# A change to a kernel

A Trainium2 kernel in raw Bass. Each change is traced through the code before it is run; then its result is given, and at the end why.

## The inputs

From the reference program:

~~~python
kernel_name = 'mk_gnn_resnorm_d1_gnn_r16_65e711'
~~~

The reference program's inputs, by name, type and shape:

~~~text
x: float32 [3125, 128]
src: int32 [100000]
dst: int32 [100000]
L0_gnn_ln1_g: float32 [2, 128]
L0_gnn_ln1_b: float32 [2, 128]
L0_gnn_Wl: float32 [2, 128, 256]
L0_gnn_bl: float32 [2, 256]
L0_gnn_Wr: float32 [2, 128, 256]
L0_gnn_br: float32 [2, 256]
L0_gnn_att: float32 [2, 2, 128]
L0_gnn_gat_b: float32 [2, 256]
L0_gnn_proj_W: float32 [2, 256, 128]
L0_gnn_proj_b: float32 [2, 128]
L0_gnn_ln2_g: float32 [2, 128]
L0_gnn_ln2_b: float32 [2, 128]
L0_gnn_W1: float32 [2, 128, 512]
L0_gnn_b1: float32 [2, 512]
L0_gnn_W2: float32 [2, 512, 128]
L0_gnn_b2: float32 [2, 128]
~~~

## The kernel

This version passes the check below. Parts that the changes do not touch are left out, as marked.

~~~python
from contextlib import ExitStack
import concourse.bass as bass
from concourse import mybir
F32 = mybir.dt.float32
BF16 = mybir.dt.bfloat16
I32 = mybir.dt.int32
I16 = mybir.dt.int16
ALU = mybir.AluOpType
ACT = mybir.ActivationFunctionType
AX = mybir.AxisListType.X
P = 128
N, D, H, L, MLP, E = 3125, 128, 2, 2, 512, 100000
HD = H * D
EPS = 1e-5
SLOPE = 0.2
K = 2
UE = K * P
NU = -(-E // UE)
UJ = -(-NU // P)
ULAST = E - (NU - 1) * UE
W = 32
S = 16
HW = H * W
NB = -(-N // W)
NT = -(-N // P)
NP = NT * P
M = 2
ROWS = 20
TILE = 16
NO = -(-(NU + 1) // M)
RING = 16
RELS = 4
TJ = -(-E // (P * P))
EFULL = (TJ - 1) * P * P
ETILES = (E - EFULL) // P
EREST = E - EFULL - ETILES * P
RC = D + 2
PAD = 1 << 13
BIG = 2.0 ** 100
TOP = 2.0 ** 96
SLOTS = 32
TRASH = SLOTS
DRIFT = 32
REST_ROWS = N - (NT - 1) * P
PIECES = -(-P // REST_ROWS)
LAST_WIN = (N - 1) // S - 1
LOST_SLOT = (LAST_WIN + 1) % SLOTS
LOST = (LAST_WIN - SLOTS + 1) // 8 + 1
CUBE = 0.044715
ROOT = 0.7978845608028654
UT = 5
assert NT % UT == 0 and N * UE == 8 * E and RING * 8 == P and K == 2 and RING % M == 0 and ROWS % M == 0 and NU % M == 1
def gnn(nc, x, src, dst, ln1_g, ln1_b, Wl, bl, Wr, br, att, gat_b, proj_W, proj_b, ln2_g, ln2_b, W1, b1,
        W2, b2, out):
    tables = [nc.dram_tensor(f"table{i}", (NP + P, H * RC), F32, kind="Internal").ap() for i in range(L)]
    xr_splits = [nc.dram_tensor(f"xr_split{i}", (3 * (NP + P), HD), BF16, kind="Internal").ap() for i in range(L)]
    x_mid = nc.dram_tensor("x_mid", (NP + P, D), F32, kind="Internal").ap()
    rel_d = nc.dram_tensor("rel_d", (UJ * P * UE,), I16, kind="Internal").ap()
    cyc_d = nc.dram_tensor("cyc_d", (UJ * P * UE,), I16, kind="Internal").ap()
    with ExitStack() as ctx:
        def sb(name, shape, dt):
            return ctx.enter_context(nc.sbuf_tensor(name, shape, dt))
# ... lines 63 to 92 left out
        eps_t = sb("eps_t", [P, 1], F32)
        xs = sb("xs", [P, NT, P], F32)
        sums = sb("sums", [P, NT], F32)
        neg_mean = sb("neg_mean", [P, NT], F32)
        var = sb("var", [P, NT], F32)
        rstd = sb("rstd", [P, NT], F32)
        acc = sb("acc", [P, SLOTS + 1, D + 1], F32)
        psum_z = [ctx.enter_context(nc.psum_tensor(f"psum{i}", [P, 512], F32)) for i in range(8)]
        sems = []
        def end_phase():
            nums = sorted(q.num for q in sems)
            runs = [i for i in range(len(nums)) if i == 0 or nums[i] != nums[i - 1] + 1] + [len(nums)]
            for i, j in zip(runs, runs[1:]):
                nc.gpsimd.dma_reset(range(nums[i], nums[j - 1] + 1))
                nc.gpsimd.sem_clear(range(nums[i], nums[j - 1] + 1))
            nc.all_engine_barrier()
            sems.clear()
        names = [0]
        def scratch(build, *args):
            names[0] += 1
            with ExitStack() as inner:
                def sbi(name, shape, dt):
                    return inner.enter_context(nc.sbuf_tensor(f"{name}_{names[0]}", shape, dt))
                with ExitStack() as si:
                    def semi(name):
                        sems.append(si.enter_context(nc.semaphore(f"{name}_{names[0]}")))
                        return sems[-1]
                    build(nc, sbi, semi, psum_z, *args)
                    end_phase()
# ... lines 122 to 151 left out
def setup(nc, sb, sem, ps, wts, given, g):
# ... lines 153 to 188 left out
    first = sb("first", [P, NU], F32)
    last = sb("last", [P, NU], F32)
# ... lines 191 to 195 left out
    junk2 = sb("junk2", [P, NU], F32)
# ... lines 197 to 214 left out
    NFULL = N // P
    FU = NU // P
    LISTS = 16 * 5
    with nc.Block() as block:
# ... lines 219 to 250 left out
            def const(ins):
                n[0] += 1
                ins.then_inc(consts, 1)
                pool.wait_ge(consts, n[0])
# ... lines 255 to 294 left out
        CONSTS = 17 + (K + 1) * H
# ... lines 296 to 298 left out
            def link(ins):
                n[0] += 1
                ins.then_inc(chain, 1)
                v.wait_ge(chain, n[0])
# ... lines 303 to 328 left out
            v.tensor_reduce(g["sums"][:, :], xs[:, :, :], AX, ALU.add).then_inc(summed, 1)
# ... lines 330 to 390 left out
            def tick(k, at, turn):
                i = at(0)
                hold(act, squared, i)
                act.activation(ps[7][:, 0:D], tile(xs, i), ACT.Square, bias=g["neg_mean"][:, bass.ds(i, 1)],
                               accum_out=g["var"][:, bass.ds(i, 1)]).then_inc(squared, 1)
# ... lines 396 to 413 left out
def hold(eng, semaphore, value, gate=None):
    if isinstance(value, int) and value <= 0:
        return
    eng.wait_ge(semaphore, value)
    if gate is not None:
        eng.sem_inc(gate)
def tiles(eng, tick, lo, tail):
    for k in range(2 * UT):
        tick(k % UT, lambda c, k=k: k + c, k // UT)
    with eng.Fori(2, NT // UT) as g:
        r = {c: eng.snap(g * UT + c) for c in range(lo, UT + 1)}
        for k in range(UT):
            tick(k, lambda c, k=k: r[k + c], g)
    for k in range(tail):
        tick(k, lambda c, k=k: NT + k + c, NT // UT)
def has(i, lag):
    return not isinstance(i, int) or 0 <= i - lag < NT
def tile(ap, i):
    return ap[:, bass.ds(i, 1), :].rearrange("p a d -> p (a d)")
def row_bc(ap, n):
    return ap.unsqueeze(2).to_broadcast([ap.shape[0], ap.shape[1], n])
def load_weights(sp, w, given, layer, done):
    l1 = slice(layer, layer + 1)
    def column(i, name):
        return w["gcol"][:, i:i + 1], given[name][l1].rearrange("l f -> f l")
# ... lines 439 to 457 left out
        sp.dma_start(to, of, allow_slow_non_contiguous=True).then_inc(done, 16)
# ... lines 459 to 491 left out
    xs, neg_mean, rstd = s["xs"], s["neg_mean"], s["rstd"]
# ... lines 493 to 498 left out
            def tick(k, at, turn):
                i = at(0)
                if has(i, 3):
                    hold(sp, row_ready, at(-2), gate)
                    sp.dma_start(s["tables"][0][bass.ds(at(-3) * P, P), :],
                                 row[:, (k - 3) % UT, :, :].rearrange("p h c -> p (h c)")
                                 ).then_inc(row_out[(k - 3) % UT], 16)
                if has(i, 5):
                    hold(sp, split_ready, at(-4), gate)
                    sp.dma_start(s["xr_splits"][0][bass.ds(at(-5) * (3 * P), 3 * P), :
                                               ].rearrange("(n q) c -> n (q c)", q=3),
                                 split[:, k, :, :].rearrange("p q c -> p (q c)")).then_inc(split_out[k], 16)
# ... lines 511 to 541 left out
            def link(ins):
                n[0] += 1
                ins.then_inc(chain, 1)
                v.wait_ge(chain, n[0])
# ... lines 546 to 618 left out
def reset_state(pool, s, state):
    pool.memset(s["step"][:, :], 0.0).then_inc(state, 1)
    pool.memset(s["count"][:, :], 0.0).then_inc(state, 1)
    pool.tensor_copy(s["win_col"][:, :], s["win_col0"][:, :]).then_inc(state, 1)
    pool.tensor_copy(s["at_x"][:, :], s["at_x0"][:, :]).then_inc(state, 1)
    pool.tensor_copy(s["at_s"][:, :], s["at_s0"][:, :]).then_inc(state, 1)
    pool.tensor_copy(s["at_a"][:, :], s["at_a0"][:, :]).then_inc(state, 1)
    pool.wait_ge(state, 6)
def reset_tables(v, s, layer, state, moved):
    v.memset(s["fresh"][:, 0:1], TOP).then_inc(moved, 1)
    v.memset(s["acc"][:, 0, :], 0.0).then_inc(moved, 1)
    v.tensor_scalar(s["tab_x"][:, :], s["at_x0"][:, :], 3.0 * S, None, ALU.mult).then_inc(moved, 1)
    v.tensor_copy(s["tab_a"][:, :], s["at_a0"][:, :]).then_inc(moved, 1)
    v.tensor_copy(s["tab_s"][:, :], s["tab_s0"][:, :]).then_inc(moved, 1)
    v.wait_ge(state, 6)
    return make_dests(v, s, layer, moved, 5)
def begin_layer(nc, sb, sem, ps, s, layer):
    state = sem("state")
    moved = sem("moved")
    with nc.Block() as block:
        @block.gpsimd
        def _(pool):
            reset_state(pool, s, state)
        @block.vector
        def _(v):
            set_dests(v, s, layer, moved, reset_tables(v, s, layer, state, moved))
# ... lines 645 to 661 left out
def set_dests(v, s, layer, moved, n):
    v.wait_ge(moved, n)
    for q in range(PIECES if layer == L - 1 else 1):
        v.tensor_scalar(s["tab_d"][:, q, :], s["dest"][:, q, :], float(lost_row(layer)), None, ALU.add
                        ).then_inc(moved, 1)
        n += 1
    v.wait_ge(moved, n)
def lost_row(layer):
    return (NT - 1) * P if layer == L - 1 else NP
def of_step(w):
    return [u for u in range(w * M, w * M + M) if 0 <= u < NU]
def step_of(u):
    return u // M
def node_step(t):
    return min(step_of(t * TILE + 20), NO - 1) + 8
def edge_pass(nc, sb, sem, ps, wts, s, layer):
    last = layer == L - 1
# ... lines 679 to 704 left out
    xo_in = [sem(f"xo_in{i}") for i in range(2)]
# ... lines 706 to 710 left out
    an_turned = sem("an_turned")
    gt_ready = sem("gt_ready")
    proj_ready = sem("proj_ready")
    y_ready = sem("y_ready")
    x1_ready = sem("x1_ready")
    mean2_ready = sem("mean2_ready")
    var2_ready = sem("var2_ready")
    std2_ready = sem("std2_ready")
    rstd2_ready = sem("rstd2_ready")
    xn2_ready = sem("xn2_ready")
    xn2_turned = sem("xn2_turned")
    h2_ready = sem("h2_ready")
    up_ready = sem("up_ready")
    a_ready = sem("a_ready")
    sq_ready = sem("sq_ready")
    cub_ready = sem("cub_ready")
    arg_ready = sem("arg_ready")
    tanh_ready = sem("tanh_ready")
    gelu_ready = sem("gelu_ready")
    down_ready = sem("down_ready")
    z2_ready = sem("z2_ready")
    x2_ready = sem("x2_ready")
    mean1_ready = sem("mean1_ready")
    var1_ready = sem("var1_ready")
    std1_ready = sem("std1_ready")
    rstd1_ready = sem("rstd1_ready")
    xn1_ready = sem("xn1_ready")
    if last:
        x0_in = [sem(f"x0_in{i}") for i in range(2)]
        xe_ready = sem("xe_ready")
        y_out = [sem(f"y_out{i}") for i in range(2)]
    else:
        x2_out = [sem(f"x2_out{i}") for i in range(2)]
# ... lines 744 to 748 left out
        xrf_ready = sem("xrf_ready")
# ... lines 750 to 772 left out
    nm, acc = s["nm"], s["acc"]
    def two(name, shape, dt=F32):
        return [sb(f"{name}{i}", [P] + shape, dt) for i in range(2)]
    xo = two("xo", [D])
    stg = two("stg", [9, D + 1])
    rden = two("rden", [H, 1])
    an = two("an", [H, D])
    gT = two("gT", [H, P])
    y1 = sb("y1", [P, D], F32)
    x1 = two("x1", [D])
    sums = sb("sums", [P, 4], F32)
    mean = sb("mean", [P, 4], F32)
    var = sb("var", [P, 4], F32)
    std = sb("std", [P, 4], F32)
    rstd = sb("rstd", [P, 4], F32)
    spare = sb("spare", [P, 4], F32)
    junk1 = sb("junk1", [P, D], F32)
    junk2 = sb("junk2", [P, D], F32)
    xn2 = two("xn2", [D])
    h2 = two("h2", [P])
    am = two("am", [MLP])
    am2 = sb("am2", [P, MLP], F32)
    arg = two("arg", [MLP])
    ge = two("ge", [MLP // P, P])
    y2 = sb("y2", [P, D], F32)
    x2 = two("x2", [D])
    xn1 = two("xn1", [D])
    if last:
        x0 = two("x0", [D])
        xe = two("xe", [D])
    else:
        xe = x2
        h1 = two("h1", [P])
        row = two("row", [H, RC])
        dots = sb("dots", [P, H, D], F32)
        xrf = two("xrf", [HD])
        rest = two("rest", [HD])
        split = two("split", [3, HD], BF16)
    END = node_step(NT - 1) + 19
    def scores(g):
        return ps[2 + g % 2]
    TAIL = NO - 5
    def sum_bank(w):
        return ps[1] if w >= TAIL and (w - TAIL) % 2 == 0 else ps[5]
    def bank(t):
        return ps[6 + t % 2] if t < NT - 1 else ps[0]
    def col2(t):
        return 0 if t % 2 == 0 else 2
    def col1(t):
        return 3 if t % 2 == 0 else 1
    def nodes(i, at):
        return [t for t in range(NT) if node_step(t) + at == i]
    def place(u):
        return u % (4 * M)
    def ring(u):
        return u // M % (ROWS // M)
    with nc.Block() as block:
# ... lines 830 to 845 left out
        def _(sp):
            def rels(i):
                n = min(RELS, NU - i)
                c = i % RING // RELS
                hold(sp, z_ready, i + RELS - RING)
                sp.dma_start(relb[0:3 * W, RELS * c:RELS * c + n, :].rearrange("p k e -> p (k e)"),
                             s["rel_d"][i * UE:(i + n) * UE].partition_broadcast(3 * W)).then_inc(rel_in[c], 16)
                sp.dma_start(relb[3 * W:P, RELS * c:RELS * c + n, :].rearrange("p k e -> p (k e)"),
                             s["cyc_d"][i * UE:(i + n) * UE].partition_broadcast(W)).then_inc(rel_in[c], 16)
            def ranges(i):
                for u in of_step(i):
                    x = sp.value_load(s["tab_x"][0:1, u:u + 1], min_val=0, max_val=3 * S * (NP // S - 2))
                    hold(sp, z_ready, u - 4 * M + 1)
                    sp.dma_start(xrw[:, place(u), :], s["xr_splits"][layer][bass.ds(x, 3 * W), :]
                                 ).then_inc(xr_in[place(u)], 16)
# ... lines 861 to 864 left out
            for i in range(END):
                for u in range((i + 4) * M, (i + 5) * M):
                    if u % RELS == 0 and u < NU:
                        rels(u)
                ranges(i + 2)
                for t in nodes(i, -2):
                    hold(sp, x1_ready, t - 1)
                    n = N - t * P if t == NT - 1 and layer == 0 else P
                    old = s["x"] if layer == 0 else s["x_mid"]
                    sp.dma_start(xo[t % 2][0:n, :], old[t * P:t * P + n, :]).then_inc(xo_in[t % 2], 16)
                if last:
                    for t in nodes(i, 4):
                        hold(sp, xe_ready, t - 1)
                        n = N - t * P if t == NT - 1 else P
                        sp.dma_start(x0[t % 2][0:n, :], s["x"][t * P:t * P + n, :]).then_inc(x0_in[t % 2], 16)
                    for t in nodes(i, 13):
                        sp.wait_ge(xn1_ready, t + 1)
                        if t == NT - 1:
                            for c in range(2):
# ... lines 884 to 887 left out
                            sp.dma_start(s["out"][bass.ds(to, n), :], xn1[t % 2][q * REST_ROWS:q * REST_ROWS + n, :]
                                         ).then_inc(y_out[t % 2], 16)
                else:
                    for t in nodes(i, 11):
                        to = sp.value_load(s["tab_d"][0:1, 0, t:t + 1], min_val=0, max_val=NP)
                        sp.wait_ge(x2_ready, t + 1)
                        sp.dma_start(s["x_mid"][bass.ds(to, P), :], x2[t % 2][:, :]).then_inc(x2_out[t % 2], 16)
                    for t in nodes(i, 16):
                        to = sp.value_load(s["tab_d"][0:1, 0, t:t + 1], min_val=0, max_val=NP)
# ... lines 897 to 921 left out
        def _(pe):
# ... lines 923 to 957 left out
            def node_work(i):
                for q, tl in [(0, nodes(i, -1)), (1, nodes(i, 0))]:
                    for t in tl:
                        pe.wait_ge(staged, t + 1)
                        if t < NT - 1:
                            hold(pe, z2_ready if last else xrf_ready, t - 1)
                        else:
                            pe.wait_ge(lz_ready, NU)
                        for m in range(2):
# ... lines 967 to 984 left out
                for t in nodes(i, 6):
                    pe.wait_ge(h2_ready, t + 1)
                    for c in range(MLP // P):
                        m = pe.matmul(bank(t)[:, c * P:c * P + P], w["w1"][:, c * P:c * P + P], h2[t % 2][:, :],
                                      start=True, stop=True)
                    m.then_inc(up_ready, 1)
                for t in nodes(i, 14):
                    if not last:
# ... lines 993 to 995 left out
            for i in range(END):
# ... lines 997 to 1003 left out
                for t in nodes(i, 5):
                    pe.wait_ge(xn2_ready, t + 1)
                    pe.transpose(bank(t)[:, 0:P], xn2[t % 2][:, :], s["ident"][:, :]).then_inc(xn2_turned, 1)
                for t in nodes(i, 13):
                    if not last:
                        pe.wait_ge(xn1_ready, t + 1)
                        pe.transpose(bank(t)[:, 0:P], xn1[t % 2][:, :], s["ident"][:, :]).then_inc(xn1_turned, 1)
                for t in nodes(i, 9):
                    pe.wait_ge(gelu_ready, t + 1)
                    for c in range(MLP // P):
                        m = pe.matmul(bank(t)[:, 0:D], ge[t % 2][:, c, :], w["w2"][:, c, :], start=(c == 0),
                                      stop=(c == MLP // P - 1))
                    m.then_inc(down_ready, 1)
                for u in of_step(i):
                    project(u)
# ... lines 1019 to 1039 left out
        def _(act):
            def relu(u):
                act.wait_ge(z_ready, u + 1)
                hold(act, score_ready, u // M - 1)
                act.activation(lz[:, u % (2 * M), :], ps[u % M][:, :], ACT.Relu).then_inc(lz_ready, 1)
            for i in range(END):
                for t in nodes(i, 6):
                    act.wait_ge(xn2_turned, t + 1)
                    hold(act, up_ready, t - 1)
                    act.activation(h2[t % 2][:, :], bank(t)[:, 0:P], ACT.Identity, bias=w["gcol"][:, 3:4],
                                   scale=w["gcol"][:, 2:3]).then_inc(h2_ready, 1)
                for t in nodes(i, 14):
                    if not last:
                        act.wait_ge(xn1_turned, t + 1)
                        hold(act, next_proj, t - 1)
                        act.activation(h1[t % 2][:, :], bank(t)[:, 0:P], ACT.Identity, bias=wn["gcol"][:, 1:2],
                                       scale=wn["gcol"][:, 0:1]).then_inc(h1_ready, 1)
                for t in nodes(i, 6):
                    if t in (NT - 3, NT - 1):
                        q = 2 if t == NT - 3 else 3
                        act.activation(spare[:, q:q + 1], s["eps_t"][:, 0:1], ACT.Tanh)
                for t in nodes(i, 2):
                    act.wait_ge(an_turned, t + 1)
                    hold(act, proj_ready, t - 1)
# ... lines 1064 to 1074 left out
                             ).then_inc(wgt_ready, 1)
                first, second = nodes(i, 4), nodes(i, 12)
                for t in first:
                    act.wait_ge(var2_ready, t + 1)
                for t in second:
                    act.wait_ge(var1_ready, t + 1)
                if first and second:
                    c = col2(first[0])
                    assert second == [first[0] - 1] and col1(second[0]) == c + 1
                    act.activation(std[:, c:c + 2], var[:, c:c + 2], ACT.Sqrt, bias=s["eps_t"][:, 0:1], scale=1.0 / D
                                   ).then_inc(std2_ready, 1)
                elif first:
                    c = col2(first[0])
                    act.activation(std[:, c:c + 1], var[:, c:c + 1], ACT.Sqrt, bias=s["eps_t"][:, 0:1], scale=1.0 / D
                                   ).then_inc(std2_ready, 1)
                elif second:
                    c = col1(second[0])
                    act.activation(std[:, c:c + 1], var[:, c:c + 1], ACT.Sqrt, bias=s["eps_t"][:, 0:1], scale=1.0 / D
                                   ).then_inc(std1_ready, 1)
                for t in nodes(i, 8):
                    act.wait_ge(arg_ready, t + 1)
                    act.activation(arg[t % 2][:, :], arg[t % 2][:, :], ACT.Tanh, scale=ROOT).then_inc(tanh_ready, 1)
                    if t in (NT - 3, NT - 1):
                        q = 0 if t == NT - 3 else 1
                        act.activation(spare[:, q:q + 1], s["eps_t"][:, 0:1], ACT.Sqrt)
                for t in nodes(i, 7):
                    act.wait_ge(up_ready, t + 1)
                    hold(act, gelu_ready, t - 1)
                    for c in range(MLP // P):
                        m = act.activation(am[t % 2][:, c * P:c * P + P], bank(t)[:, c * P:c * P + P], ACT.Identity,
                                           bias=w["b1_col"][:, c:c + 1])
                    m.then_inc(a_ready, 1)
                    act.wait_ge(a_ready, t + 1)
                    hold(act, arg_ready, t)
                    act.activation(am2[:, :], am[t % 2][:, :], ACT.Square).then_inc(sq_ready, 1)
                old = of_step(i - 3)
                if old:
                    n, c = len(old) * HW, (i - 3) % 4
                    act.wait_ge(max_ready, min(i - 1, NO))
                    hold(act, ex_turned, i - 4)
                    act.activation(ex[0:n, (i - 3) % 2, :], hold_s[0:n, c, :], ACT.Exp, bias=peak[0:n, c:c + 1],
                                   scale=-1.0).then_inc(ex_ready, 1)
                new = of_step(i - 1)
                if new:
# ... lines 1119 to 1136 left out
                             acc[:, bass.ds(o, 8), :].rearrange("p a c -> p (a c)"))
                    o = act.value_load(s["tab_s"][0:1, t + 1:t + 2], min_val=0, max_val=SLOTS - 8)
                    act.copy(stg[t % 2][:, 8, :], acc[:, bass.ds(o, 1), :].rearrange("p a c -> p (a c)")).then_inc(staged, 1)
                for t in nodes(i, 10):
                    act.wait_ge(mean1_ready, t + 1)
                    hold(act, var1_ready, t)
                    c = col1(t)
                    act.activation(junk1[:, :], xe[t % 2][:, :], ACT.Square, bias=mean[:, c:c + 1],
                                   accum_out=var[:, c:c + 1]).then_inc(var1_ready, 1)
                for t in nodes(i, 3):
                    act.wait_ge(mean2_ready, t + 1)
                    hold(act, var2_ready, t)
                    c = col2(t)
                    act.activation(junk2[:, :], x1[t % 2][:, :], ACT.Square, bias=mean[:, c:c + 1],
                                   accum_out=var[:, c:c + 1]).then_inc(var2_ready, 1)
                if not last:
                    for t in nodes(i, 15):
                        act.wait_ge(xrf_ready, t + 1)
                        hold(act, split_out[t % 2], t // 2 * 16)
                        act.copy(split[t % 2][:, 0, :], xrf[t % 2][:, :]).then_inc(hi_ready, 1)
# ... lines 1157 to 1160 left out
        def _(v):
            def one_hot(i):
                for u in of_step(i):
                    if u % RELS == 0 or u == of_step(i)[0]:
                        v.wait_ge(rel_in[u % RING // RELS], (u // RING + 1) * 32)
                    m = v.tensor_scalar(oh[:, u % (3 * M), :], relb[:, u % RING, :], s["win_col"][:, 0:1],
                                        s["less"][:, 0:1], ALU.is_equal, ALU.subtract)
                m.then_inc(oh_ready, 1)
# ... lines 1169 to 1196 left out
            def slots_of(b):
                return [v.value_load(s["tab_a"][0:1, u:u + 1], min_val=0, max_val=TRASH) for u in of_step(b)]
            def next_pass():
                v.wait_ge(added, NO)
                v.scalar_tensor_tensor(hop[:, :], s["at_s"][:, :], float(TRASH), s["at_a"][:, :], ALU.add, ALU.subtract
                                       ).then_inc(moved, 1)
                v.wait_ge(moved, 1)
                v.tensor_tensor(hop[:, :], hop[:, :], s["at_a"][:, :], ALU.subtract).then_inc(moved, 1)
                v.wait_ge(moved, 2)
                v.scalar_tensor_tensor(s["at_a"][:, :], hop[:, :], s["gen"][0:1, :], s["at_a"][:, :], ALU.mult, ALU.add
                                       ).then_inc(moved, 1)
                v.tensor_scalar(s["at_x"][:, :], s["at_x"][:, :], s["step"][0:1, :], float(NP // S - 2), ALU.add, ALU.min
                                ).then_inc(moved, 1)
                v.tensor_scalar(s["at_s"][:, :], s["at_s"][:, :], s["step"][0:1, :], None, ALU.add).then_inc(moved, 1)
                v.scalar_tensor_tensor(s["win_col"][:, :], s["step"][:, :], float(S), s["win_col"][:, :], ALU.mult, ALU.add
                                       ).then_inc(moved, 1)
                v.tensor_scalar(s["fresh"][:, 0:1], s["fresh"][:, 0:1], s["sign"][:, 0:1], None, ALU.mult
                                ).then_inc(moved, 1)
            def next_tables():
                v.wait_ge(moved, 7)
                v.tensor_scalar(hop[:, :], s["at_s"][:, :], SLOTS - 0.5, float(-SLOTS), ALU.is_ge, ALU.mult
                                ).then_inc(moved, 1)
                v.scalar_tensor_tensor(s["step"][:, :], s["gen"][:, :], 2.0, s["step"][:, :], ALU.mult, ALU.subtract
                                       ).then_inc(moved, 1)
                v.tensor_scalar(s["tab_x"][:, :], s["at_x"][:, :], 3.0 * S, None, ALU.mult).then_inc(moved, 1)
                v.tensor_copy(s["tab_a"][:, :], s["at_a"][:, :]).then_inc(moved, 1)
                v.tensor_scalar(s["count"][:, :], s["count"][:, :], 1.0, None, ALU.add).then_inc(moved, 1)
                v.wait_ge(moved, 12)
                v.tensor_tensor(s["at_s"][:, :], s["at_s"][:, :], hop[:, :], ALU.add).then_inc(moved, 1)
                v.wait_ge(moved, 13)
                v.tensor_scalar(ci[:, :], s["at_s"][0:1, 0:1], SLOTS / 2, None, ALU.add).then_inc(moved, 1)
                v.wait_ge(moved, 14)
                v.tensor_scalar(ci[:, :], ci[:, :], SLOTS - 8, None, ALU.bitwise_and).then_inc(moved, 1)
                v.wait_ge(moved, 15)
                v.tensor_copy(cf[:, :], ci[:, :]).then_inc(moved, 1)
                v.wait_ge(moved, 16)
                v.tensor_scalar(tf[:, :], s["tab_s0"][:, :], -1.0, cf[:, 0:1], ALU.mult, ALU.add).then_inc(moved, 1)
                v.wait_ge(moved, 17)
                v.tensor_scalar(tf[:, :], tf[:, :], s["step"][0:1, :], 0.5, ALU.mult, ALU.mult).then_inc(moved, 1)
                return make_dests(v, s, layer, moved, 18)
# ... lines 1237 to 1250 left out
            for i in range(END):
# ... lines 1252 to 1274 left out
                    v.tensor_tensor(an[t % 2][:, :, :], c[:, :, 0:D], rden[t % 2][:, :, :].to_broadcast([P, H, D]),
                                    ALU.mult).then_inc(an_ready, 1)
                for t in nodes(i, 3):
                    c = col2(t)
                    v.wait_ge(proj_ready, t + 1)
                    v.tensor_tensor(y1[:, :], bank(t)[:, 0:D], w["pb_row"][:, :], ALU.add).then_inc(y_ready, 1)
                    v.wait_ge(y_ready, t + 1)
                    v.wait_ge(xo_in[t % 2], (t // 2 + 1) * 16)
                    hold(v, x2_ready, t - 1)
                    v.tensor_tensor_reduce(x1[t % 2][:, :], y1[:, :], xo[t % 2][:, :], 1.0, 0.0, ALU.add, ALU.add,
                                           sums[:, c:c + 1]).then_inc(x1_ready, 1)
                    v.wait_ge(x1_ready, t + 1)
                    v.tensor_scalar(mean[:, c:c + 1], sums[:, c:c + 1], -1.0 / D, None, ALU.mult).then_inc(mean2_ready, 1)
                for t in nodes(i, 10):
                    c = col1(t)
                    v.wait_ge(down_ready, t + 1)
                    v.scalar_tensor_tensor(y2[:, :], bank(t)[:, 0:D], 0.5, w["b2_row"][:, :], ALU.mult, ALU.add
                                           ).then_inc(z2_ready, 1)
                    v.wait_ge(z2_ready, t + 1)
                    if last:
                        v.tensor_tensor(x2[t % 2][:, :], y2[:, :], x1[t % 2][:, :], ALU.add).then_inc(x2_ready, 1)
                        v.wait_ge(x2_ready, t + 1)
                        v.wait_ge(x0_in[t % 2], (t // 2 + 1) * 16)
                        hold(v, xn1_ready, t - 1)
                        v.tensor_tensor_reduce(xe[t % 2][:, :], x2[t % 2][:, :], x0[t % 2][:, :], 1.0, 0.0, ALU.add,
                                               ALU.add, sums[:, c:c + 1]).then_inc(xe_ready, 1)
                        v.wait_ge(xe_ready, t + 1)
                    else:
                        hold(v, x2_out[t % 2], t // 2 * 16)
                        hold(v, xn1_ready, t - 1)
                        v.tensor_tensor_reduce(x2[t % 2][:, :], y2[:, :], x1[t % 2][:, :], 1.0, 0.0, ALU.add, ALU.add,
                                               sums[:, c:c + 1]).then_inc(x2_ready, 1)
                        v.wait_ge(x2_ready, t + 1)
                    v.tensor_scalar(mean[:, c:c + 1], sums[:, c:c + 1], -1.0 / D, None, ALU.mult).then_inc(mean1_ready, 1)
                for t in nodes(i, 15):
                    if not last:
                        v.wait_ge(next_proj, t + 1)
# ... lines 1312 to 1316 left out
                        v.tensor_tensor(xrf[t % 2][:, :], bank(t)[:, HD:2 * HD], wn["blr"][:, HD:2 * HD], ALU.add
                                        ).then_inc(xrf_ready, 1)
                        v.wait_ge(row_made, t + 1)
                        for h in range(H):
# ... lines 1321 to 1335 left out
                if first:
# ... lines 1337 to 1339 left out
                    v.wait_ge(std2_ready, t + 1)
                    v.reciprocal(rstd[:, c:c + n], std[:, c:c + n]).then_inc(rstd2_ready, 1)
                    v.wait_ge(rstd2_ready, t + 1)
                    hold(v, xn2_turned, t - 1)
                    v.tensor_scalar(xn2[t % 2][:, :], x1[t % 2][:, :], mean[:, c:c + 1], rstd[:, c:c + 1], ALU.add,
                                    ALU.mult).then_inc(xn2_ready, 1)
                for t in second:
                    c = col1(t)
                    if not first:
                        b[0] += 1
                        v.wait_ge(std1_ready, b[0])
                        v.reciprocal(rstd[:, c:c + 1], std[:, c:c + 1]).then_inc(rstd1_ready, 1)
                        v.wait_ge(rstd1_ready, b[0])
                    if last:
                        hold(v, y_out[t % 2], t // 2 * (16 * PIECES))
                    else:
                        hold(v, xn1_turned, t - 1)
                    v.tensor_scalar(xn1[t % 2][:, :], xe[t % 2][:, :], mean[:, c:c + 1], rstd[:, c:c + 1], ALU.add,
                                    ALU.mult).then_inc(xn1_ready, 1)
                for t in nodes(i, 7):
                    v.wait_ge(sq_ready, t + 1)
                    v.tensor_scalar(am2[:, :], am2[:, :], CUBE, 1.0, ALU.mult, ALU.add).then_inc(cub_ready, 1)
                    v.wait_ge(cub_ready, t + 1)
                    hold(v, gelu_ready, t - 1)
                    v.tensor_tensor(arg[t % 2][:, :], am2[:, :], am[t % 2][:, :], ALU.mult).then_inc(arg_ready, 1)
                for t in nodes(i, 8):
                    v.wait_ge(tanh_ready, t + 1)
                    hold(v, down_ready, t - 1)
                    v.scalar_tensor_tensor(ge[t % 2][:, :, :].rearrange("p c n -> p (c n)"), arg[t % 2][:, :], 1.0,
                                           am[t % 2][:, :], ALU.add, ALU.mult).then_inc(gelu_ready, 1)
                if not last:
                    for t in nodes(i, 17):
                        v.wait_ge(mid_ready, t + 1)
# ... lines 1373 to 1379 left out
                    v.wait_ge(cleared, 1)
                if i == node_step(NT - 1) + 4:
                    next_pass()
                if i == node_step(NT - 1) + 13:
                    tables_moved = next_tables()
            v.wait_ge(listed, 1)
            v.wait_ge(staged, NT)
            v.tensor_tensor(s["tab_s"][:, :], tf[:, :], s["tab_s0"][:, :], ALU.add).then_inc(moved, 1)
            set_dests(v, s, layer, moved, tables_moved + 1)
_INS = ['x', 'src', 'dst', 'L0_gnn_ln1_g', 'L0_gnn_ln1_b', 'L0_gnn_Wl', 'L0_gnn_bl', 'L0_gnn_Wr', 'L0_gnn_br',
        'L0_gnn_att', 'L0_gnn_gat_b', 'L0_gnn_proj_W', 'L0_gnn_proj_b', 'L0_gnn_ln2_g', 'L0_gnn_ln2_b', 'L0_gnn_W1',
        'L0_gnn_b1', 'L0_gnn_W2', 'L0_gnn_b2']
_OUTS = [((N, D), 'float32')]
def kernel(**inputs):
# ... lines 1394 to 1399 left out
    for name in _INS:
        a = _np.ascontiguousarray(inputs[name])
        arrays[f"in_{name}_dram"] = a
        args.append(nc.dram_tensor(f"in_{name}_dram", a.shape, _mybir.dt.from_np(a.dtype), kind="ExternalInput").ap())
    for i, (shape, dtype) in enumerate(_OUTS):
        dt = _mybir.dt.from_np(_np.dtype(dtype))
        args.append(nc.dram_tensor(f"out_{i}_dram", shape, dt, kind="ExternalOutput").ap())
# ... lines 1407 to 1411 left out
~~~

## The check

Each version is built for the chip and then run in the instruction-level simulator with its race detector on. The run must end, and the outputs must be finite and agree with the reference within bounds. A version can fail by a data race, a semaphore race, a deadlock, NaN or inf, wrong values, a read of memory that it has not written, or a refusal by the build. The simulator fills memory that was never written with NaN and refuses most reads of bytes that still belong to an earlier tile. The race detector takes semaphore waits and drains, with what follows from them, as order. Queue order serves between TensorE's matmuls and transposes, except in the row-tile case below; on another engine it does not order a compute instruction's write after an earlier compute instruction's read, whatever the distance. It also counts as data races, when nothing orders them, two engines on one PSUM bank and 32-partition quadrant, reads included; two matmuls from different row tiles of one tiling mode into one bank and quadrant; and two Pool instructions in which different Q7 cores both read or both write the same 16 partitions, the cores being counted from each operand's start partition. A wait on an engine's compute instruction covers its earlier compute instructions. Most reads of SBUF or PSUM bytes last written under another tensor's name are refused, padding included.

## Change 1, to the kernel above

~~~diff
--- before.py
+++ after.py
@@ -711,33 +711,28 @@
     an_turned = sem("an_turned")
     gt_ready = sem("gt_ready")
     proj_ready = sem("proj_ready")
-    y_ready = sem("y_ready")
+    xo_ready = sem("xo_ready")
     x1_ready = sem("x1_ready")
-    mean2_ready = sem("mean2_ready")
-    var2_ready = sem("var2_ready")
+    stats2_ready = sem("stats2_ready")
+    moments2_ready = sem("moments2_ready")
     std2_ready = sem("std2_ready")
     rstd2_ready = sem("rstd2_ready")
     xn2_ready = sem("xn2_ready")
     xn2_turned = sem("xn2_turned")
     h2_ready = sem("h2_ready")
     up_ready = sem("up_ready")
-    a_ready = sem("a_ready")
-    sq_ready = sem("sq_ready")
-    cub_ready = sem("cub_ready")
-    arg_ready = sem("arg_ready")
-    tanh_ready = sem("tanh_ready")
     gelu_ready = sem("gelu_ready")
     down_ready = sem("down_ready")
-    z2_ready = sem("z2_ready")
+    rest1_ready = sem("rest1_ready")
     x2_ready = sem("x2_ready")
-    mean1_ready = sem("mean1_ready")
-    var1_ready = sem("var1_ready")
+    stats1_ready = sem("stats1_ready")
+    moments1_ready = sem("moments1_ready")
     std1_ready = sem("std1_ready")
     rstd1_ready = sem("rstd1_ready")
     xn1_ready = sem("xn1_ready")
     if last:
         x0_in = [sem(f"x0_in{i}") for i in range(2)]
-        xe_ready = sem("xe_ready")
+        both_rest = sem("both_rest")
         y_out = [sem(f"y_out{i}") for i in range(2)]
     else:
         x2_out = [sem(f"x2_out{i}") for i in range(2)]
@@ -778,37 +773,29 @@
     rden = two("rden", [H, 1])
     an = two("an", [H, D])
     gT = two("gT", [H, P])
-    y1 = sb("y1", [P, D], F32)
     x1 = two("x1", [D])
-    sums = sb("sums", [P, 4], F32)
-    mean = sb("mean", [P, 4], F32)
-    var = sb("var", [P, 4], F32)
     std = sb("std", [P, 4], F32)
     rstd = sb("rstd", [P, 4], F32)
     spare = sb("spare", [P, 4], F32)
-    junk1 = sb("junk1", [P, D], F32)
-    junk2 = sb("junk2", [P, D], F32)
+    xob = two("xob", [D])
+    x1b = two("x1b", [D])
+    stats = two("stats", [2, 6])
+    moments = sb("moments", [P, 4, 2], F32)
     xn2 = two("xn2", [D])
     h2 = two("h2", [P])
-    am = two("am", [MLP])
-    am2 = sb("am2", [P, MLP], F32)
-    arg = two("arg", [MLP])
     ge = two("ge", [MLP // P, P])
-    y2 = sb("y2", [P, D], F32)
     x2 = two("x2", [D])
     xn1 = two("xn1", [D])
     if last:
         x0 = two("x0", [D])
-        xe = two("xe", [D])
     else:
-        xe = x2
         h1 = two("h1", [P])
         row = two("row", [H, RC])
         dots = sb("dots", [P, H, D], F32)
         xrf = two("xrf", [HD])
         rest = two("rest", [HD])
         split = two("split", [3, HD], BF16)
-    END = node_step(NT - 1) + 19
+    END = node_step(NT - 1) + 17
     def scores(g):
         return ps[2 + g % 2]
     TAIL = NO - 5
@@ -821,7 +808,7 @@
     def col1(t):
         return 3 if t % 2 == 0 else 1
     def nodes(i, at):
-        return [t for t in range(NT) if node_step(t) + at == i]
+        return [t for t in range(NT) if node_step(t) + at - (2 if at >= 12 and t >= NT - 2 else 0) == i]
     def place(u):
         return u % (4 * M)
     def ring(u):
@@ -868,13 +855,13 @@
                         rels(u)
                 ranges(i + 2)
                 for t in nodes(i, -2):
-                    hold(sp, x1_ready, t - 1)
+                    hold(sp, xo_ready, t - 1)
                     n = N - t * P if t == NT - 1 and layer == 0 else P
                     old = s["x"] if layer == 0 else s["x_mid"]
                     sp.dma_start(xo[t % 2][0:n, :], old[t * P:t * P + n, :]).then_inc(xo_in[t % 2], 16)
                 if last:
-                    for t in nodes(i, 4):
-                        hold(sp, xe_ready, t - 1)
+                    for t in nodes(i, 1):
+                        hold(sp, rest1_ready, t - 1)
                         n = N - t * P if t == NT - 1 else P
                         sp.dma_start(x0[t % 2][0:n, :], s["x"][t * P:t * P + n, :]).then_inc(x0_in[t % 2], 16)
                     for t in nodes(i, 13):
@@ -888,7 +875,7 @@
                             sp.dma_start(s["out"][bass.ds(to, n), :], xn1[t % 2][q * REST_ROWS:q * REST_ROWS + n, :]
                                          ).then_inc(y_out[t % 2], 16)
                 else:
-                    for t in nodes(i, 11):
+                    for t in nodes(i, 10):
                         to = sp.value_load(s["tab_d"][0:1, 0, t:t + 1], min_val=0, max_val=NP)
                         sp.wait_ge(x2_ready, t + 1)
                         sp.dma_start(s["x_mid"][bass.ds(to, P), :], x2[t % 2][:, :]).then_inc(x2_out[t % 2], 16)
@@ -960,7 +947,7 @@
                     for t in tl:
                         pe.wait_ge(staged, t + 1)
                         if t < NT - 1:
-                            hold(pe, z2_ready if last else xrf_ready, t - 1)
+                            hold(pe, x2_ready if last else xrf_ready, t - 1)
                         else:
                             pe.wait_ge(lz_ready, NU)
                         for m in range(2):
@@ -1008,7 +995,7 @@
                     if not last:
                         pe.wait_ge(xn1_ready, t + 1)
                         pe.transpose(bank(t)[:, 0:P], xn1[t % 2][:, :], s["ident"][:, :]).then_inc(xn1_turned, 1)
-                for t in nodes(i, 9):
+                for t in nodes(i, 8):
                     pe.wait_ge(gelu_ready, t + 1)
                     for c in range(MLP // P):
                         m = pe.matmul(bank(t)[:, 0:D], ge[t % 2][:, c, :], w["w2"][:, c, :], start=(c == 0),
@@ -1054,10 +1041,6 @@
                         hold(act, next_proj, t - 1)
                         act.activation(h1[t % 2][:, :], bank(t)[:, 0:P], ACT.Identity, bias=wn["gcol"][:, 1:2],
                                        scale=wn["gcol"][:, 0:1]).then_inc(h1_ready, 1)
-                for t in nodes(i, 6):
-                    if t in (NT - 3, NT - 1):
-                        q = 2 if t == NT - 3 else 3
-                        act.activation(spare[:, q:q + 1], s["eps_t"][:, 0:1], ACT.Tanh)
                 for t in nodes(i, 2):
                     act.wait_ge(an_turned, t + 1)
                     hold(act, proj_ready, t - 1)
@@ -1075,38 +1058,34 @@
                              ).then_inc(wgt_ready, 1)
                 first, second = nodes(i, 4), nodes(i, 12)
                 for t in first:
-                    act.wait_ge(var2_ready, t + 1)
+                    act.wait_ge(moments2_ready, t + 1)
                 for t in second:
-                    act.wait_ge(var1_ready, t + 1)
+                    act.wait_ge(moments1_ready, t + 1)
                 if first and second:
                     c = col2(first[0])
                     assert second == [first[0] - 1] and col1(second[0]) == c + 1
-                    act.activation(std[:, c:c + 2], var[:, c:c + 2], ACT.Sqrt, bias=s["eps_t"][:, 0:1], scale=1.0 / D
+                    act.activation(std[:, c:c + 2], moments[:, c:c + 2, 1], ACT.Sqrt, bias=s["eps_t"][:, 0:1]
                                    ).then_inc(std2_ready, 1)
                 elif first:
                     c = col2(first[0])
-                    act.activation(std[:, c:c + 1], var[:, c:c + 1], ACT.Sqrt, bias=s["eps_t"][:, 0:1], scale=1.0 / D
+                    act.activation(std[:, c:c + 1], moments[:, c:c + 1, 1], ACT.Sqrt, bias=s["eps_t"][:, 0:1]
                                    ).then_inc(std2_ready, 1)
+                    if first[0] == NT - 1:
+                        act.activation(spare[:, 2:3], s["eps_t"][:, 0:1], ACT.Gelu_apprx_tanh)
                 elif second:
                     c = col1(second[0])
-                    act.activation(std[:, c:c + 1], var[:, c:c + 1], ACT.Sqrt, bias=s["eps_t"][:, 0:1], scale=1.0 / D
+                    act.activation(std[:, c:c + 1], moments[:, c:c + 1, 1], ACT.Sqrt, bias=s["eps_t"][:, 0:1]
                                    ).then_inc(std1_ready, 1)
-                for t in nodes(i, 8):
-                    act.wait_ge(arg_ready, t + 1)
-                    act.activation(arg[t % 2][:, :], arg[t % 2][:, :], ACT.Tanh, scale=ROOT).then_inc(tanh_ready, 1)
+                for t in nodes(i, 7):
+                    act.wait_ge(up_ready, t + 1)
+                    hold(act, down_ready, t - 1)
+                    for c in range(MLP // P):
+                        m = act.activation(ge[t % 2][:, c, :], bank(t)[:, c * P:c * P + P], ACT.Gelu_apprx_tanh,
+                                           bias=w["b1_col"][:, c:c + 1])
+                    m.then_inc(gelu_ready, 1)
                     if t in (NT - 3, NT - 1):
                         q = 0 if t == NT - 3 else 1
                         act.activation(spare[:, q:q + 1], s["eps_t"][:, 0:1], ACT.Sqrt)
-                for t in nodes(i, 7):
-                    act.wait_ge(up_ready, t + 1)
-                    hold(act, gelu_ready, t - 1)
-                    for c in range(MLP // P):
-                        m = act.activation(am[t % 2][:, c * P:c * P + P], bank(t)[:, c * P:c * P + P], ACT.Identity,
-                                           bias=w["b1_col"][:, c:c + 1])
-                    m.then_inc(a_ready, 1)
-                    act.wait_ge(a_ready, t + 1)
-                    hold(act, arg_ready, t)
-                    act.activation(am2[:, :], am[t % 2][:, :], ACT.Square).then_inc(sq_ready, 1)
                 old = of_step(i - 3)
                 if old:
                     n, c = len(old) * HW, (i - 3) % 4
@@ -1137,18 +1116,6 @@
                              acc[:, bass.ds(o, 8), :].rearrange("p a c -> p (a c)"))
                     o = act.value_load(s["tab_s"][0:1, t + 1:t + 2], min_val=0, max_val=SLOTS - 8)
                     act.copy(stg[t % 2][:, 8, :], acc[:, bass.ds(o, 1), :].rearrange("p a c -> p (a c)")).then_inc(staged, 1)
-                for t in nodes(i, 10):
-                    act.wait_ge(mean1_ready, t + 1)
-                    hold(act, var1_ready, t)
-                    c = col1(t)
-                    act.activation(junk1[:, :], xe[t % 2][:, :], ACT.Square, bias=mean[:, c:c + 1],
-                                   accum_out=var[:, c:c + 1]).then_inc(var1_ready, 1)
-                for t in nodes(i, 3):
-                    act.wait_ge(mean2_ready, t + 1)
-                    hold(act, var2_ready, t)
-                    c = col2(t)
-                    act.activation(junk2[:, :], x1[t % 2][:, :], ACT.Square, bias=mean[:, c:c + 1],
-                                   accum_out=var[:, c:c + 1]).then_inc(var2_ready, 1)
                 if not last:
                     for t in nodes(i, 15):
                         act.wait_ge(xrf_ready, t + 1)
@@ -1275,37 +1242,15 @@
                     v.tensor_tensor(an[t % 2][:, :, :], c[:, :, 0:D], rden[t % 2][:, :, :].to_broadcast([P, H, D]),
                                     ALU.mult).then_inc(an_ready, 1)
                 for t in nodes(i, 3):
-                    c = col2(t)
                     v.wait_ge(proj_ready, t + 1)
-                    v.tensor_tensor(y1[:, :], bank(t)[:, 0:D], w["pb_row"][:, :], ALU.add).then_inc(y_ready, 1)
-                    v.wait_ge(y_ready, t + 1)
-                    v.wait_ge(xo_in[t % 2], (t // 2 + 1) * 16)
-                    hold(v, x2_ready, t - 1)
-                    v.tensor_tensor_reduce(x1[t % 2][:, :], y1[:, :], xo[t % 2][:, :], 1.0, 0.0, ALU.add, ALU.add,
-                                           sums[:, c:c + 1]).then_inc(x1_ready, 1)
-                    v.wait_ge(x1_ready, t + 1)
-                    v.tensor_scalar(mean[:, c:c + 1], sums[:, c:c + 1], -1.0 / D, None, ALU.mult).then_inc(mean2_ready, 1)
-                for t in nodes(i, 10):
-                    c = col1(t)
+                    v.wait_ge(xo_ready, t + 1)
+                    v.tensor_tensor(x1[t % 2][:, :], bank(t)[:, 0:D], xob[t % 2][:, :], ALU.add).then_inc(x1_ready, 1)
+                for t in nodes(i, 9):
                     v.wait_ge(down_ready, t + 1)
-                    v.scalar_tensor_tensor(y2[:, :], bank(t)[:, 0:D], 0.5, w["b2_row"][:, :], ALU.mult, ALU.add
-                                           ).then_inc(z2_ready, 1)
-                    v.wait_ge(z2_ready, t + 1)
-                    if last:
-                        v.tensor_tensor(x2[t % 2][:, :], y2[:, :], x1[t % 2][:, :], ALU.add).then_inc(x2_ready, 1)
-                        v.wait_ge(x2_ready, t + 1)
-                        v.wait_ge(x0_in[t % 2], (t // 2 + 1) * 16)
-                        hold(v, xn1_ready, t - 1)
-                        v.tensor_tensor_reduce(xe[t % 2][:, :], x2[t % 2][:, :], x0[t % 2][:, :], 1.0, 0.0, ALU.add,
-                                               ALU.add, sums[:, c:c + 1]).then_inc(xe_ready, 1)
-                        v.wait_ge(xe_ready, t + 1)
-                    else:
+                    v.wait_ge(rest1_ready, t + 1)
+                    if not last:
                         hold(v, x2_out[t % 2], t // 2 * 16)
-                        hold(v, xn1_ready, t - 1)
-                        v.tensor_tensor_reduce(x2[t % 2][:, :], y2[:, :], x1[t % 2][:, :], 1.0, 0.0, ALU.add, ALU.add,
-                                               sums[:, c:c + 1]).then_inc(x2_ready, 1)
-                        v.wait_ge(x2_ready, t + 1)
-                    v.tensor_scalar(mean[:, c:c + 1], sums[:, c:c + 1], -1.0 / D, None, ALU.mult).then_inc(mean1_ready, 1)
+                    v.tensor_tensor(x2[t % 2][:, :], bank(t)[:, 0:D], x1b[t % 2][:, :], ALU.add).then_inc(x2_ready, 1)
                 for t in nodes(i, 15):
                     if not last:
                         v.wait_ge(next_proj, t + 1)
@@ -1341,8 +1286,8 @@
                     v.reciprocal(rstd[:, c:c + n], std[:, c:c + n]).then_inc(rstd2_ready, 1)
                     v.wait_ge(rstd2_ready, t + 1)
                     hold(v, xn2_turned, t - 1)
-                    v.tensor_scalar(xn2[t % 2][:, :], x1[t % 2][:, :], mean[:, c:c + 1], rstd[:, c:c + 1], ALU.add,
-                                    ALU.mult).then_inc(xn2_ready, 1)
+                    v.tensor_scalar(xn2[t % 2][:, :], x1[t % 2][:, :], moments[:, c, 0:1], rstd[:, c:c + 1],
+                                    ALU.subtract, ALU.mult).then_inc(xn2_ready, 1)
                 for t in second:
                     c = col1(t)
                     if not first:
@@ -1354,19 +1299,32 @@
                         hold(v, y_out[t % 2], t // 2 * (16 * PIECES))
                     else:
                         hold(v, xn1_turned, t - 1)
-                    v.tensor_scalar(xn1[t % 2][:, :], xe[t % 2][:, :], mean[:, c:c + 1], rstd[:, c:c + 1], ALU.add,
-                                    ALU.mult).then_inc(xn1_ready, 1)
-                for t in nodes(i, 7):
-                    v.wait_ge(sq_ready, t + 1)
-                    v.tensor_scalar(am2[:, :], am2[:, :], CUBE, 1.0, ALU.mult, ALU.add).then_inc(cub_ready, 1)
-                    v.wait_ge(cub_ready, t + 1)
-                    hold(v, gelu_ready, t - 1)
-                    v.tensor_tensor(arg[t % 2][:, :], am2[:, :], am[t % 2][:, :], ALU.mult).then_inc(arg_ready, 1)
-                for t in nodes(i, 8):
-                    v.wait_ge(tanh_ready, t + 1)
-                    hold(v, down_ready, t - 1)
-                    v.scalar_tensor_tensor(ge[t % 2][:, :, :].rearrange("p c n -> p (c n)"), arg[t % 2][:, :], 1.0,
-                                           am[t % 2][:, :], ALU.add, ALU.mult).then_inc(gelu_ready, 1)
+                    v.tensor_scalar(xn1[t % 2][:, :], x2[t % 2][:, :], moments[:, c, 0:1], rstd[:, c:c + 1],
+                                    ALU.subtract, ALU.mult).then_inc(xn1_ready, 1)
+                for t in nodes(i, 3):
+                    v.wait_ge(x1_ready, t + 1)
+                    v.bn_stats(stats[t % 2][:, 0, :], x1[t % 2][:, :]).then_inc(stats2_ready, 1)
+                    v.wait_ge(stats2_ready, t + 1)
+                    v.bn_aggr(moments[:, col2(t), :], stats[t % 2][:, 0, :]).then_inc(moments2_ready, 1)
+                for t in nodes(i, 9):
+                    v.wait_ge(x2_ready, t + 1)
+                    v.bn_stats(stats[t % 2][:, 1, :], x2[t % 2][:, :]).then_inc(stats1_ready, 1)
+                    v.wait_ge(stats1_ready, t + 1)
+                    v.bn_aggr(moments[:, col1(t), :], stats[t % 2][:, 1, :]).then_inc(moments1_ready, 1)
+                for t in nodes(i, 1):
+                    v.wait_ge(xo_in[t % 2], (t // 2 + 1) * 16)
+                    v.tensor_tensor(xob[t % 2][:, :], xo[t % 2][:, :], w["pb_row"][:, :], ALU.add).then_inc(xo_ready, 1)
+                for t in nodes(i, 5):
+                    if last:
+                        v.tensor_tensor(x1b[t % 2][:, :], x1[t % 2][:, :], w["b2_row"][:, :], ALU.add
+                                        ).then_inc(both_rest, 1)
+                        v.wait_ge(both_rest, t + 1)
+                        v.wait_ge(x0_in[t % 2], (t // 2 + 1) * 16)
+                        v.tensor_tensor(x1b[t % 2][:, :], x1b[t % 2][:, :], x0[t % 2][:, :], ALU.add
+                                        ).then_inc(rest1_ready, 1)
+                    else:
+                        v.tensor_tensor(x1b[t % 2][:, :], x1[t % 2][:, :], w["b2_row"][:, :], ALU.add
+                                        ).then_inc(rest1_ready, 1)
                 if not last:
                     for t in nodes(i, 17):
                         v.wait_ge(mid_ready, t + 1)
@@ -1380,7 +1338,7 @@
                     v.wait_ge(cleared, 1)
                 if i == node_step(NT - 1) + 4:
                     next_pass()
-                if i == node_step(NT - 1) + 13:
+                if i == node_step(NT - 1) + 5:
                     tables_moved = next_tables()
             v.wait_ge(listed, 1)
             v.wait_ge(staged, NT)
~~~

### Trace

1. The hunks in order.
- Semaphores: the `y_ready`, mean, var, GELU-stage, `z2_ready` and `xe_ready` names go. `xo_ready`, `stats*`, `moments*`, `rest1_ready` and `both_rest` come.
- Buffers: y1, sums, mean, var, junk1/2, am, am2, arg, y2 and xe go. xob, x1b, stats [2,6] pairs and moments [P,4,2] come. `END` goes from +19 to +17.
- `nodes`: offsets of 12 and above move 2 steps earlier for t = 23, 24.
- SP: the xo gate becomes `xo_ready`, x0 loads move from step 4 to 1, and the x_mid store moves from 11 to 10.
- PE: the bank gate becomes `x2_ready`, and down matmuls move from 9 to 8.
- ACT: Tanh preload, Identity, Square, Tanh and the two variance passes go. Sqrt reads `moments`, and GELU goes directly into `ge` at step 7.
- DVE: x1 = bank + xob, x2 = bank + x1b, bn_stats/bn_aggr, xob at step 1, x1b at step 5. `next_tables` moves from +13 to +5.

2. Step numbers. NU = 391 and NO = 196, so `node_step(t)` = min(8t+10, 195)+8: 18 for t=0, 194 for 22, 202 for 23, 203 for 24. END = 220, so the last i is 219. Offset 17 becomes 15 for t=24, at i=218, inside the loop. Even an unseen offset 18 would land on 219.

3. Does `assert second == [first[0] - 1]` hold? For t below 23, second(t) is at 8t+30 and first(t+1) at 8t+30, so they pair. second(22) = 206 = first(23). first(24) = 207 stands alone. second(23) = 202+10 = 212 and second(24) = 213 stand alone, giving `std1_ready` 1 and 2, matched by `b[0]`. first(0) at 22 is alone. Columns: first odd has c=2 and second even has 3; first even has c=0 and second odd has 1. The assertion holds.

4. Arithmetic. Before, `ge` held (1+tanh)·a and the 0.5 came at y2. Now GELU is complete in `ge` and x2 adds the bank unscaled, so the factor goes consistently. x1b = x1 + b2, plus x0 in the last layer; x2 then equals the old xe. The old `mean` held a negative and used ADD; the new one holds the mean and uses `ALU.subtract`. The old `var` was a sum with `scale=1.0 / D`; bn_aggr gives the variance, and the scale is gone. Values agree, apart from rounding.

5. xo and xob. SP loads xo[t%2] at -2 after `hold(sp, xo_ready, t - 1)`, so tile t-2's only reader is done. Before writing xob at step 1, DVE has already passed `v.wait_ge(x1_ready, t + 1)` for tile t-2 in its stats block (t=24: 204 against 197). That orders the same-engine write after the read. RAW is covered by `xo_ready` at step 3. For t=24 in layer 0 only 53 rows arrive; xo[0] already has full rows from earlier even tiles, under the same name.

6. Is `pb_row` loaded by step 1? Formerly its first read followed `proj_ready`; now it is at i=19 for t=0, before that wait. The weight load's wait is in left-out lines. Each `scratch` phase ends with an all-engine barrier; with that wait ahead of it, the printed lines show no gap. They do not show the closing line either; this remains the least visible spot.

7. x1[t%2]. Readers of tile t-2 are bn_stats (3), xn2 (4) and the x1b add (5). DVE at step 9 of t-2 runs `v.wait_ge(rest1_ready, t + 1)`, which covers all three. For t=24, that wait is at 203 and the write at 206. For t=23 they are 195 and 205. The removed `hold(v, x2_ready, t - 1)` is thus replaced.

8. x1b[t%2] and x0. x1b's reader is x2 (t-2), awaited by `v.wait_ge(x2_ready, t + 1)` at step 9 of t-2: 203 against 208 for t=24. The in-place second add follows `both_rest`. The x0 load waits on `rest1_ready` ≥ t-1, the second add of t-2; at 204 for t=24 it needs tile 22's step 199. No cycle arises.

9. x2[t%2]. The hold on `xn1_ready` vanished. The readers are bn_stats, xn1 (t-2), and SP's x_mid store. xn1(22) issues at 206 in the `second` loop; afterwards in that same iteration DVE waits `stats2_ready` 25 for t=24, whose bn_stats follows xn1(22). x2(24) comes at 212. For a middle t, xn1(t-2) is at 8t+14, a wait on x1 at 8t+21 follows, and x2 is at 8t+27. For the store, the overwrite is gated by `x2_out`.

10. stats and moments. The stats slot 0 reader bn_aggr(t-2) is covered by the `rest1_ready` wait of t-2; slot 1's by waits on later DVE instructions at step 3 of t. Readers of moments col2(t-2) are ACT's Sqrt, closed by DVE's `std2_ready` wait, and xn2, issued before the new bn_stats whose semaphore DVE awaits. For col1(24)=3, the reader xn1(22) is at 206, with bn_aggr at 212 after the `stats1_ready` wait. xn1's pointer scalar `moments[:, c, 0:1]` is ordered through ACT's `moments1_ready` wait and then std2/std1. While ACT reads columns 2,3 at 206, DVE writes column 0.

11. std and rstd. ACT overwrites std after `moments2_ready` or `moments1_ready`, a DVE instruction later than the old reciprocal. For rstd col 3 written at 213, reader xn1(22) at 206 is covered by the stats wait there. For column 1 at 212, its reader was at 198.

12. PSUM and `ge`. ACT GELU waits `up_ready`; PE's down matmul overwrites the bank after `gelu_ready`, carried by the fourth activation and covering the first three. `ge[t%2]` is protected by `hold(act, down_ready, t - 1)`. DVE reads after `down_ready`. PE transposes xn1 into that bank after `xn1_ready`, later than x2. In the last layer the next user waits `x2_ready` ≥ t-1, so tile t-2's final bank read is done. Tiles 22, 23, 24 use ps[6], ps[7], ps[0]. Pairs of engines on a bank stay ordered; the Trainium skill makes this necessary even for two readers.

13. Deadlock. The chain runs PE up 6, ACT 7, PE 8, DVE 9, SP 10, each one step later. For t=24: DVE x2 at 212, ACT Sqrt at 213, DVE xn1 at 213, PE transpose 214, ACT h1 215, PE 215, DVE 216. For t=23 everything is one step earlier. In an iteration, ACT's Sqrt(23) at 212 needs `moments1_ready` 24 from DVE's 211. No engine waits on something its own later work feeds.

14. `next_tables` at 208. `next_pass` at 207 makes seven increments, matching `v.wait_ge(moved, 7)`. tab_x's last SP read is for step 195, issued at 193, upstream of `added` ≥ NO. tab_s and tab_d are still written only after the loop, behind `listed` and `staged`. make_dests is left out; the printed reader of `dest` is DVE's `set_dests`.

15. Space and legality. Over 9 KiB per partition is removed net. bn_stats takes 128 fp32 from SBUF into 6 values, bn_aggr gives 2; the strided `moments[:, c:c+2, 1]` is an ordinary free-axis step. `spare` cells 0, 1, 2 are each written once. DVE adds have at most one PSUM tensor input.

16. Forecast: a pass. The riskiest access is the x2 overwrite with its hold removed; the `stats2_ready` wait after xn1(22) closes it. The early `pb_row` read keeps a small remainder.

Verdict before the run: it passes the check (chance of passing: 85 in 100).

### Result

The version passed the check. It also gave the right result on a Trainium2 chip.

## Why change 1 passed

A near version deadlocked:

~~~text
DeadlockException: Deadlock detected!
simulate(): machine quiescent with 20 timeline(s) still parked — deadlock:
  Core 0: DVE waits for ACT, ACT waits for DVE.
  The program has branches, so an instruction said to be still to come may never run.
  Core 0: DVE is stuck at I-37993 (Reciprocal, kernel.py:1296): std1_ready_3 (Sem231) is 0 and must be >= 1. ACT I-26642 (Activation, kernel.py:1077) would add 1, but ACT is stuck at it; 1 more instruction would add to it.
  Core 0: ACT is stuck at I-26642 (Activation, kernel.py:1077): moments1_ready_3 (Sem230) is 23 and must be >= 24. DVE I-27925 (BNStatsAggregate, kernel.py:1313) adds 1 on each pass of its loop, an
~~~

From that version to this one:

~~~diff
--- before.py
+++ after.py
@@ -796,5 +796,5 @@
         rest = two("rest", [HD])
         split = two("split", [3, HD], BF16)
-    END = node_step(NT - 1) + 15
+    END = node_step(NT - 1) + 17
     def scores(g):
         return ps[2 + g % 2]
@@ -809,5 +809,5 @@
         return 3 if t % 2 == 0 else 1
     def nodes(i, at):
-        return [t for t in range(NT) if node_step(t) + at - (3 if at >= 12 and t >= NT - 2 else 0) == i]
+        return [t for t in range(NT) if node_step(t) + at - (2 if at >= 12 and t >= NT - 2 else 0) == i]
     def place(u):
         return u % (4 * M)
~~~

The schedule of the last two tiles could most easily have broken. `node_step(23)` is 202, and DVE issues the `bn_aggr` that raises `moments1_ready` to 24 under `nodes(i, 9)`, at i = 211. Within an iteration DVE runs `for t in second:` before that block. ACT's Sqrt under `nodes(i, 12)` waits `moments1_ready` ≥ t + 1.

The passing line subtracts 2, so tile 23's second stage falls at 202 + 12 - 2 = 212, one iteration after its moments. Tile 24 has 212 and 213.

The near version subtracts 3, which puts tile 23's second stage at 211. DVE then reaches the Reciprocal first and waits for `std1_ready` ≥ 1. ACT's Sqrt waits for 24. The `bn_aggr` that would supply it stands later in DVE's own stream. The message names `std1_ready_3` at 0, `moments1_ready_3` at 23, and a DVE BNStatsAggregate as what adds to the latter; its line is cut off there, and that tile 23's `bn_aggr` is still to come follows from the code.

The rule comes from the code: with DVE's printed order, tile 23's second stage must lie in a later iteration than its `nodes(i, 9)` block. The message confirms the cycle. The passing version also gave the right result on the chip. The near version on a chip is not run; two engines waiting on each other would likely hang there too.

The trace in hindsight. Step 13 decided it: "ACT's Sqrt(23) at 212 needs `moments1_ready` 24 from DVE's 211" is the very margin of one iteration that the near version lost. Step 3 had supplied the numbers, 212 and 213 for the second stage.

Step 6 rested on left-out lines for the load of `pb_row`; the pass raised no unwritten read or race there, which settles that doubt for the simulator, though the closing line stays unprinted. Step 14 left make_dests open, and the pass shows no fault there either. Step 16 named the x2 overwrite as the riskiest access; the near run shows that the slot of the last tiles' second stage was at least as tight.

To carry over. When a software-pipelined loop moves the last tiles' stages earlier, check for each engine that a stage waiting on another engine's result does not stand, in the same iteration, before its own block that feeds that result.
